# A change to a kernel

A Trainium2 kernel in raw Bass. Each change is traced through the code before it is run; then its result is given, and at the end why.

## The inputs

The reference program's inputs, by name, type and shape:

~~~text
L0_attn_x: float32 [2, 4096, 256]
L0_attn_f_in_proj: float32 [1024, 256]
L0_attn_f_conv_w: float32 [512, 1, 4]
L0_attn_f_conv_b: float32 [512]
L0_attn_f_x_proj: float32 [96, 512]
L0_attn_f_dt_w: float32 [512, 64]
L0_attn_f_dt_b: float32 [512]
L0_attn_f_A_log: float32 [512, 16]
L0_attn_f_D: float32 [512]
L0_attn_f_out_proj: float32 [256, 512]
L0_attn_b_in_proj: float32 [1024, 256]
L0_attn_b_conv_w: float32 [512, 1, 4]
L0_attn_b_conv_b: float32 [512]
L0_attn_b_x_proj: float32 [96, 512]
L0_attn_b_dt_w: float32 [512, 64]
L0_attn_b_dt_b: float32 [512]
L0_attn_b_A_log: float32 [512, 16]
L0_attn_b_D: float32 [512]
L0_attn_b_out_proj: float32 [256, 512]
L0_attn_ln_g: float32 [256]
L0_attn_ln_b: float32 [256]
L0_ffn_w1_w: float32 [1024, 256]
L0_ffn_w1_s: float32 [1024]
L0_ffn_w2_w: float32 [1024, 256]
L0_ffn_w2_s: float32 [1024]
L0_ffn_h1_w: float32 [1024, 1024]
L0_ffn_h1_s: float32 [1024]
L0_ffn_h2_w: float32 [1024, 1024]
L0_ffn_h2_s: float32 [1024]
L0_ffn_w3_w: float32 [256, 1024]
L0_ffn_w3_s: float32 [256]
L0_c: float32 [2, 256]
L0_wmod: float32 [256, 1536]
~~~

## The kernel

This version passes the check below. Parts that the changes do not touch are left out, as marked.

~~~python
from contextlib import ExitStack
import concourse.bass as bass
from concourse import mybir
F32 = mybir.dt.float32
F32R = mybir.dt.float32r
BF16 = mybir.dt.bfloat16
I32 = mybir.dt.int32
ALU = mybir.AluOpType
ACT = mybir.ActivationFunctionType
P = 128
BATCH, SEQ, DM = 2, 4096, 256
DI, DS, DCONV, DTR, DH = 512, 16, 4, 64, 1024
LNK = 7
T = 512
# ... lines 15 to 18 left out
TS = T // P
KM = DM // P
KI = DI // P
KH = DH // P
HALO = DCONV - 1
B0 = DTR
# ... lines 25 to 28 left out
NU = 2 * DS
J_LN, J_X, J_CONV, J_B, J_DT, J_Z = (0, 1), (2, 3, 4, 5), (6, 7, 8, 9), 10, (11, 12, 13, 14), (15, 16, 17, 18)
# ... lines 31 to 35 left out
AT_B, AT_C = 28, 36
NFB = 2
BANK = (0, 1, 0, 1, 0, 1, 0, 1, 0, 1, 1, 1, 1, 0, 1, 0, 1, 0, 1, 1, 0, 1, 0, 0, 0, 0, 0, 0)
START = {J_B: AT_B, J_C: AT_C, **{j: g for jobs, gs in AT.items() for j, g in zip(jobs, gs)}}
FIRST_Z = (56, 58, 51, 37)
FIRST_START = {**START, **dict(zip(J_Z, FIRST_Z))}
# ... lines 42 to 45 left out
FRONT = tuple(j for j in START if j not in TAIL and j not in MID)
NDA = 3
NH, NDBX = 8, 4
# ... lines 49 to 51 left out
A_UNITS = tuple(A_FIRST + A_STEP * i for i in range(NA))
B_UNITS = tuple(k for k in range(NU) if k not in A_UNITS)
NBU, NDG, DIAG = len(B_UNITS), 2, T + 1
D_UNITS = tuple(k for k in range(NU) if k not in P_UNITS)
ND, NP = len(D_UNITS), len(P_UNITS)
ACT_LAG, DVE_LAG = 3, 2
# ... lines 58 to 60 left out
AT_EXP = (51, 56)
AT_LNP = (51, 58)
NORM_STAT, NORM_AGGR, RSTD_S = 4, 5, 8
AT_XD = (13, 16, 18, 21)
ADD_S = (29, 0)
U_S = (30, 10)
BP = 4
NB = NU // BP
SINIT = 2
# ... lines 70 to 80 stand in the diff
    def __init__(self, ps, c, d):
        self.ps, self.c, self.d = ps, c, d
        self.batch = d % BATCH
        self.step = c + d // BATCH if isinstance(c, int) else c + (d // BATCH)
    def go(self, k):
        if isinstance(self.c, int):
            n = self.number() + k
            return Chunk(n // NCH, n % NCH // BATCH, n % BATCH)
        return Chunk(self.ps, self.c, self.d + k)
    def number(self):
        return NCH * self.ps + BATCH * self.c + self.d if isinstance(self.c, int) else None
    def first(self):
        return self.number() == 0
# ... lines 94 to 104 left out
def wait(eng, sem, value):
    if not (isinstance(value, int) and value <= 0):
        eng.wait_ge(sem, value)
def adaln_mamba_ffn(nc, a, out, yb_dram, yf_dram, xn_dram, b_dram, w_raw):
# ... lines 109 to 113 left out
    with ExitStack() as ctx:
        def sem(name):
            return ctx.enter_context(nc.semaphore(name))
        def sbuf(c, name, shape, dt=F32):
            return c.enter_context(nc.sbuf_tensor(name, shape, dt))
        bank = [ctx.enter_context(nc.psum_tensor(f"bank{i}", [P, T], F32)) for i in range(8)]
# ... lines 120 to 124 left out
        fcol = sbuf(ctx, "fcol", [P, 4, KH])
        any_odd = sbuf(ctx, "any_odd", [1, 1], I32)
# ... lines 127 to 129 left out
        with ExitStack() as early:
            passes = {n: sbuf(early, n, shape) for n, shape in (
                ("w_in", [P, KM, 2 * DI]), ("diag", [P, KI * DCONV, P]), ("dt0", [P, KI, T]), ("u0", [P, KI, T]),
                ("xx", [P, BATCH, TS, DM]), ("hT", [P, KM, T]), ("xpre", [P, KI, T + HALO]))}
# ... lines 134 to 142 left out
        sbuf(ctx, "rest", [P, KI, HALO])
        S = {n: sem(n) for n in SEM_NAMES}
        J = Join(S, x1, base, jx, jy, xn2, gain, norm_c, stat2, mvj, mv2)
        d_dram = nc.dram_tensor("d_dram", (BATCH, NA, P * DIAG), F32, kind="Internal").ap()
        c_dram = nc.dram_tensor("c_dram", (BATCH, DS, T), F32, kind="Internal").ap()
        mamba(nc, a, bank, ident, cols, mod, gain, norm_c, fcol, any_odd, passes, w1, w2, J, x_v, yb_v, yf_v, xn_v, b_dram,
              c_dram, d_dram, w_raw, S)
# ... lines 150 to 156 stand in the diff
    "c_fill", "d_zero", "d_init", "d_st", "d_in0", "d_in1", "a_fill", "weigh_d", "weigh_p", "turned", "skip", "y_turned", "y_evac",
    "y_out", "xn_in", "xn_out",
]
class Join:
    FJN, FLN = 10, 5
    def __init__(self, S, x1, base, jx, jy, xn, gain, norm_c, stat, mvj, mv):
        self.S, self.x1, self.base, self.jx, self.jy, self.xn = S, x1, base, jx, jy, xn
# ... lines 164 to 172 left out
    def make_base(self, dve, ch, step):
        S, q, base = self.S, ch.batch, self.base
# ... lines 175 to 177 left out
        if step == 1:
            dve.wait_ge(S["join"], ch.at(self.FJN, 1))
            dve.wait_ge(S["jx_in"], ch.at(16, 16))
            dve.tensor_tensor(base[:, :, :], base[:, :, :], self.jx[:, :, :], ALU.add).then_inc(S["join"], 1)
        if step == 2:
            dve.wait_ge(S["join"], ch.at(self.FJN, 2))
            dve.tensor_tensor(base[:, :, :], base[:, :, :], self.gains(2, q, TS), ALU.add).then_inc(S["join"], 1)
    def join(self, dve, ch, step):
        S, q, x1, mvj, stat = self.S, ch.batch, self.x1, self.mvj, self.stat
        if step == 0:
            dve.wait_ge(S["yf_in"], ch.at(16, 16))
            dve.sem_inc(S["go"], 1)
            dve.wait_ge(S["yb_in"], ch.at(16, 16))
            dve.sem_inc(S["go"], 1)
            dve.wait_ge(S["join"], ch.at(self.FJN, 3))
            dve.tensor_tensor(x1[:, q, :, :], x1[:, q, :, :], self.jy[:, :, :], ALU.add).then_inc(S["join"], 1)
        if step == 1:
# ... lines 195 to 199 left out
            dve.sem_inc(S["go"], 1)
# ... lines 201 to 204 left out
            dve.tensor_scalar(mvj[:, :, 2], mvj[:, :, 1], 1 / 16, EPS, ALU.mult, ALU.add).then_inc(S["join"], 1)
# ... lines 206 to 217 left out
    def norm(self, dve, ch, step, xn_free):
        S, q, x1, mv, stat = self.S, ch.batch, self.x1, self.mv, self.stat
        if step == 0:
            dve.wait_ge(S["join"], ch.at(self.FJN, self.FJN))
            dve.sem_inc(S["go"], 1)
            wait(dve, S["ln2"], ch.at(self.FLN, -1))
# ... lines 224 to 227 left out
            dve.sem_inc(S["go"], 1)
# ... lines 229 to 238 left out
    def powers(self, pool, ch):
        S, mvj, mv, norm_c = self.S, self.mvj, self.mv, self.norm_c
# ... lines 241 to 243 left out
        pool.tensor_tensor(mv[:, :, 3], mv[:, :, 1], norm_c[:, 0, :], ALU.add).then_inc(S["ln2"], 1)
# ... lines 245 to 248 left out
class Gains:
    BRANCH, FFN = 13, 8
    def __init__(self, pool, S, done):
        self.pool, self.S, self.n = pool, S, done
    def step(self, ins):
        self.n += 1
        ins.then_inc(self.S["gain_p"], 1)
        self.pool.wait_ge(self.S["gain_p"], self.n)
# ... lines 257 to 279 left out
def mamba(nc, a, bank, ident, cols, mod, gain, norm_c, fcol, any_odd, passes, w1, w2, J, x_v, yb_v, yf_v, xn_v, b_dram,
          c_dram, d_dram, w_raw, S):
    FB, DA, CB, YB = bank[0:2], bank[2:5], bank[5], bank[6:8]
    fill, drain = [S[f"fill{i}"] for i in range(NFB)], [S[f"drain{i}"] for i in range(NFB)]
    b_in, c_in, d_in = (S["b_in0"], S["b_in1"]), (S["c_in0"], S["c_in1"]), (S["d_in0"], S["d_in1"])
    PASS = ("b_", "f_")
    HW = 2 * P
    with ExitStack() as c:
# ... lines 288 to 299 left out
        xD = sb("xD", [P, KI, T])
# ... lines 301 to 307 left out
        uT = sb("uT", [P, TS, HW])
        dg = sb("dg", [P, NDG, TS, P])
        one_r = c.enter_context(nc.sbuf_tensor("m_one_r", [P, 1], BF16))
        odd_sum = sb("odd_sum", [1, 1])
        dbB = sb("dbB", [P, T])
        Ct = sb("Ct", [P, BATCH, TS, 2 * DS])
        Bs = sb("Bs", [P, 2, BP, T])
        Cs = sb("Cs", [P, 2, T])
        dBx = sb("dBx", [P, NDBX, 2, T])
        h = sb("h", [P, NH, 2, T])
        state = sb("state", [P, BATCH, NU, 2])
        acc = sb("acc", [P, TS, HW])
        ysb = sb("ysb", [P, TS, DM])
# ... lines 321 to 354 left out
        def wait_drained(eng, ch, i):
            b, k = job(ch, i)
            eng.wait_ge(drain[b], k + 1)
        def wait_free(eng, ch, i):
            b, k = job(ch, i)
            wait(eng, drain[b], k)
# ... lines 361 to 371 left out
        def weighed(k):
            return sum(j < k for j in (P_UNITS if k in P_UNITS else D_UNITS))
        def made(k):
            return sum(j < k for j in B_UNITS) if k >= 0 else sum(j < k + NU for j in B_UNITS) - NBU
        def dbx_ring(ch, k):
            return ch.at(NBU, made(k))
        pieces = []
        for name in FFN_WEIGHTS:
            rows_p = PIECE // a[name].shape[1] * P
# ... lines 381 to 396 stand in the diff
            if k == 1:
                return dt0[:, j, :]
# ... lines 399 to 404 left out
        def _(sp):
# ... lines 406 to 408 left out
            def load_out(ps):
                sp.dma_start(w_out[:, :, :], a[PASS[ps] + "out_projT"].rearrange("(k p) n -> p k n", p=P)
                             ).then_inc(S["w_out"], 16)
            def load_x(ch):
                if rev(ch):
                    wait(sp, S["ln"], ch.at(LNK, 0))
                    sp.dma_start(xy[:, :, :], x_v[ch.batch, ch.time(True)]).then_inc(S["x_in"], 16)
# ... lines 416 to 418 left out
                    sp.sem_inc(S["go"], 1)
                    sp.wait_ge(S["xn_out"], 16 * NCH)
                sp.sem_inc(S["go"], 1)
                sp.dma_start(xn[:, :, :], xn_v[ch.batch, ch.time(False)]).then_inc(S["xn_in"], 16)
            def store_xn(ch):
                sp.wait_ge(S["ln"], ch.at(LNK, 7))
                sp.dma_start(xn_v[ch.batch, ch.time(True)], xn[:, :, :]).then_inc(S["xn_out"], 16)
            def store_b(ch):
                wait_drained(sp, ch, J_B)
                sp.dma_start(b_dram[ch.batch], dbB[B0:B0 + DS, :]).then_inc(S["b_st"], 16)
                sp.dma_start(c_dram[ch.batch], dbB[B0 + DS:B0 + 2 * DS, :]).then_inc(S["b_st"], 16)
            def store_diagonals(ch):
                wait_drained(sp, ch, J_B)
                if ch.first():
                    sp.sem_inc(S["go"], 1)
                    sp.wait_ge(S["d_init"], 16 * BATCH * NA)
                s = B0 + A_FIRST - DS
                by_diagonal = d_dram[ch.batch].rearrange("i (p w) -> i p w", w=DIAG)
                for n in range(TS):
                    sp.dma_start(by_diagonal[:, :, n * P], dbB[s:s + A_STEP * (NA - 1) + 1:A_STEP, n * P:(n + 1) * P],
                                 allow_slow_non_contiguous=True).then_inc(S["d_st"], 16)
            def load_b(ch, j):
                wait(sp, S["dbx"], ch.at(NBU, made(BP * (j - 1))))
                if j == 0:
                    sp.sem_inc(S["go"], 1)
                    sp.wait_ge(S["b_st"], ch.at(32, 32))
                s = BP * j % DS
                sp.dma_start(Bs[:, j % 2, :, :], b_dram[ch.batch, s:s + BP, :].partition_broadcast(P)
                             ).then_inc(b_in[j % 2], 16)
            def load_c(ch, n):
                i = ch.at(NP, n)
                wait(sp, S["weigh_p"], i - 1)
                if n == 0:
                    sp.sem_inc(S["go"], 1)
                    sp.wait_ge(S["b_st"], ch.at(32, 32))
                sp.dma_start(Cs[:, i % 2, :], c_dram[ch.batch, P_UNITS[n] % DS, :].partition_broadcast(P)
                             ).then_inc(c_in[i % 2], 16)
            def load_d(ch, i):
                n = ch.at(NA, i)
                wait(sp, S["a_fill"], 2 * (n - NDG + 1))
                if i == 0:
                    sp.sem_inc(S["go"], 1)
                    sp.wait_ge(S["d_st"], ch.at(64, 64))
                sp.dma_start(dg[:, n % NDG, :, :], d_dram[ch.batch, i, 0:P * T].rearrange("(p t c) -> p t c", t=TS, c=P)
                             ).then_inc(d_in[n % NDG], 16)
            def store_y(ch):
                wait_drained(sp, ch, J_OUT[0])
                sp.sem_inc(S["go"], 1)
                wait_drained(sp, ch, J_OUT[1])
                y_v = yb_v if rev(ch) else yf_v
                sp.dma_start(y_v[ch.batch, ch.time(rev(ch))], ysb[:, :, :]).then_inc(S["y_out"], 16)
            def prologue(ch):
# ... lines 471 to 473 left out
                load_x(ch)
                for k in range(KM):
# ... lines 476 to 507 stand in the diff
                wait_filled(sp, ch, J_Z[-1])
                sp.sem_inc(S["go"], 1)
                sp.wait_ge(S["dbx"], ch.at(NBU, 0))
                sp.sem_inc(S["go"], 1)
# ... lines 512 to 515 left out
                for i, name in enumerate(("ln_g", "ln_b", "w3_s")):
                    sp.dma_start(lng[:, i, :], a[name].partition_broadcast(P)).then_inc(S["lng_in"], 16)
# ... lines 518 to 520 left out
                sp.wait_ge(S["w_raw"], 16 * sum(w.shape[0] // RAW_ROWS for w in w_raw.values()))
# ... lines 522 to 524 left out
            def body(ch):
                if ch.last():
                    wait_filled(sp, ch, J_Z[-1])
                    load_front(1)
                if ch.ps == 1 and ch.number() == NCH + 1:
                    wait_filled(sp, ch.go(-2), J_OUT[1])
# ... lines 531 to 538 stand in the diff
                    load_ffn(ch)
                load_b(ch, 2)
# ... lines 541 to 548 stand in the diff
                if norms(ch, 2):
                    store_xn(ch.go(2))
                load_c(ch, 7)
                load_b(ch, 6)
                if has(ch, 1):
                    store_b(ch.go(1))
                load_d(ch, 2)
                load_c(ch, 8)
                load_c(ch, 9)
                load_d(ch, 3)
                load_b(ch, 7)
# ... lines 560 to 563 left out
                load_d(ch, 4)
                if has(ch, 1):
                    store_diagonals(ch.go(1))
                    load_b(ch.go(1), 0)
                    load_b(ch.go(1), 1)
# ... lines 569 to 572 left out
        def _(pe):
# ... lines 574 to 584 left out
            def front(ch, g):
                q = ch.batch
# ... lines 587 to 594 left out
                for m in range(KI):
# ... lines 596 to 613 left out
                    if g == AT_DT[m]:
                        if m == 0:
                            wait_drained(pe, ch, J_B)
# ... lines 617 to 623 left out
                if g == AT_C:
                    rows = B0 + 2 * DS
                    wait_drained(pe, ch, J_B)
# ... lines 627 to 643 left out
            def fill_a(ch, g):
                for i, k in enumerate(A_UNITS):
# ... lines 646 to 653 left out
                    pe.wait_ge(S["scan"], tile - NDA + 1)
# ... lines 655 to 677 left out
            def spread_c(ch, k):
# ... lines 679 to 683 left out
                wait(pe, S["weigh_d"], ch.at(ND, n))
                s = DS + k % DS
                for t in range(TS):
                    mm = pe.matmul(CB[:, t * P:(t + 1) * P], Ct[:, ch.batch, t, s:s + 1].broadcast_to((P, P)), ident[:, :],
                                   start=True, stop=True, is_transpose=True)
                mm.then_inc(S["c_fill"], 1)
            def turn_h(ch, k, b):
                s = k % DS
                if b == 0:
                    if s == 0:
                        wait(pe, S["y_evac"], ch.at(4, 2 * (k // DS)))
# ... lines 695 to 698 left out
                for t in range(2):
                    for m in range(2):
                        o = t * HW + m * P
                        tok = (2 * b + t) * P
                        mm = pe.matmul(YB[b][:, o:o + P], h[:, k % NH, m, tok:tok + P], ident[:, :],
# ... lines 704 to 707 left out
            def turn_skip(ch, half):
                pe.wait_ge(S["skip"], ch.at(KI, 2 * half + 2))
                for t in range(TS):
                    for m in range(2):
                        o = t % 2 * HW + m * P
                        mm = pe.matmul(YB[t // 2][:, o:o + P], xD[:, 2 * half + m, t * P:(t + 1) * P], ident[:, :],
                                       start=False, stop=True, is_transpose=True, skip_group_check=True)
                mm.then_inc(S["y_turned"], 1)
            def body(ch):
                for k in range(NU):
                    spread = unit(ch, k - W_LAG)
# ... lines 719 to 724 stand in the diff
                            turn_h(*done, b)
                            if b == 1 and done[1] % DS == DS - 1:
                                turn_skip(done[0], done[1] // DS)
# ... lines 728 to 737 left out
            def sum_odd(n):
                for i in (2 * n, 2 * n + 1):
                    pe.wait_ge(S["p_ne"], i + 1)
                    for o in (0, T):
                        mm = pe.matmul(YB[1][0:1, :], one_r[:, :], flags(i)[:, o:o + T], start=(i == 0 and o == 0),
                                       stop=(i == 2 * NPIECE - 1 and o == T))
                    mm.then_inc(S["p_sum"], 1)
            def prologue(ch):
                pe.wait_ge(S["const"], 5)
                pe.sem_inc(S["go"], 1)
                pe.wait_ge(S["silu_c"], 1)
                pe.sem_inc(S["go"], 1)
                pe.wait_ge(S["wm_in"], 32)
                for j in range(4):
                    for k in range(KM):
                        mm = pe.matmul(YB[0][:, 2 * j:2 * j + 2], wm_first(k)[:, j * P:(j + 1) * P], cs[:, k, :],
                                       start=(k == 0), stop=(k == KM - 1))
# ... lines 755 to 762 stand in the diff
                    k = g - at
                    if not 0 <= k < KM:
# ... lines 765 to 769 left out
                            pe.sem_inc(S["go"], 1)
# ... lines 771 to 796 left out
        def _(act):
            def front(ch, g):
                q = ch.batch
                cv = cols[:, ch.ps, :]
# ... lines 801 to 813 stand in the diff
                for k in range(KM):
                    if g == AT_LN[k]:
                        if ch.first() and k == 0:
                            act.wait_ge(S["mod"], 2)
                            act.sem_inc(S["go"], 1)
# ... lines 819 to 822 left out
                for m in range(KI):
                    if g == AT_X[m] + KM - 1:
                        if m == 0:
                            wait(act, S["halo"], ch.at(2, -2))
# ... lines 827 to 831 left out
                        if m == KI - 1:
                            for i in (KI - 2, KI - 1):
# ... lines 834 to 837 left out
                    if g == AT_CONV[m] + DCONV - 1:
                        wait_filled(act, ch, J_CONV[m])
                        b = BANK[J_CONV[m]]
# ... lines 841 to 846 stand in the diff
                if g == AT_B + KI - 1:
                    wait(act, S["b_st"], ch.at(32, 0))
                    if not ch.first():
                        act.sem_inc(S["go"], 1)
                        act.wait_ge(S["d_st"], ch.at(64, 0))
                    rows = B0 + 2 * DS
                    wait_filled(act, ch, J_B)
                    act.copy(dbB[0:rows, :], FB[BANK[J_B]][0:rows, :]).then_inc(drain[BANK[J_B]], 1)
                if g == AT_C:
                    rows = B0 + 2 * DS
                    wait(act, S["c_fill"], ch.at(ND, -ND))
                    wait_filled(act, ch, J_C)
                    turned = FB[BANK[J_C]][:, 0:TS * rows].rearrange("p (t s) -> p t s", s=rows)
                    act.copy(Ct[:, q, :, :], turned[:, :, B0:]).then_inc(drain[BANK[J_C]], 1)
                for m in range(KI):
# ... lines 862 to 867 left out
            def xi_silu(ch, g):
                for half in range(2):
                    if g == AT_XI[half]:
                        if half == 0:
                            wait(act, S["u_ready"], ch.at(2, 0))
# ... lines 873 to 875 left out
                        act.activation(xi[:, m:m + 2, :], u[ch.batch][:, m:m + 2, :], ACT.Silu).then_inc(S["xi"], 1)
            def scale_skip(ch, g):
                for m in range(KI):
                    if g == AT_XD[m]:
                        if m == 0:
                            act.wait_ge(S["xi"], ch.at(2, 2))
                            act.sem_inc(S["go"], 1)
                            wait(act, S["y_turned"], ch.at(2, 0))
                        col = COL_D + m
                        act.activation(xD[:, m, :], xi[:, m, :], ACT.Copy, scale=cols[:, ch.ps, col:col + 1]
# ... lines 886 to 903 left out
                    act.sem_inc(S["go"], 1)
                    wait_filled(act, before[0], J_Y[before[1] + 1])
                    act.sem_inc(S["go"], 1)
# ... lines 907 to 910 left out
            def tail(ch, g):
                for i in range(2):
                    if g == AT_OUT[i] + 3 + ACT_LAG:
                        if i == 0:
                            wait(act, S["y_out"], ch.at(16, 0))
# ... lines 916 to 919 left out
            def norm_x(ch):
                wait(act, S["xn_out"], ch.at(16, 0))
                if not ch.first():
                    act.sem_inc(S["go"], 1)
                    wait_filled(act, ch.go(-1), J_LN[1])
                    act.sem_inc(S["go"], 1)
# ... lines 926 to 929 left out
            def decay(ch, k):
                j, m = divmod(k, 2)
                half, s = divmod(j, DS)
                if s == 0 and m == 0:
                    if ch.first() and half == 0:
                        act.wait_ge(S["a_cols"], 3)
                        act.sem_inc(S["go"], 1)
                    act.wait_ge(S["dt_done"], ch.at(2, half + 1))
                if j in A_UNITS:
                    if m == 0:
                        act.wait_ge(S["turned"], ch.at(NU, j - NH + 1))
                    out = h[:, j % NH, m, :]
                else:
                    wait(act, S["scan"], ch.at(STEPS, k - NDA + 1))
                    out = DA[ch.at(STEPS, k) % NDA][:, :]
                m += 2 * half
                col = COL_A + m * DS + s
                act.activation(out, dt[ch.batch][:, m, :], ACT.Exp, scale=cols[:, ch.ps, col:col + 1]
                               ).then_inc(S["da"], 1)
            def keep_uT(ch, k):
                for m in range(2):
                    if k == AT_UT[m] + ACT_LAG:
                        wait_filled(act, ch, J_UT[m])
                        wait(act, S["a_fill"], ch.at(2 * NA, 0))
                        b = BANK[J_UT[m]]
                        act.copy(uT[:, :, m * P:(m + 1) * P], FB[b][:, :].rearrange("p (t n) -> p t n", n=P)
                                 ).then_inc(drain[b], 1)
            def rows(g):
                for e, at in enumerate(AT_ROWS):
                    if g != at + KM - 1 + ACT_LAG:
# ... lines 960 to 972 left out
                    ins.then_inc(drain[R_BANK], 1)
            copies = [(w_raw[name][r:r + RAW_ROWS], a[name][r:r + RAW_ROWS]) for name in w_raw
# ... lines 975 to 981 stand in the diff
                        evacuate(ch.go(-1), 1)
                    keep_uT(ch, k)
# ... lines 984 to 996 left out
                        if old:
                            keep_state(old[0], old[1] // 2)
# ... lines 999 to 1008 stand in the diff
                act.activation(cs[:, :, :], ct[:, :, :], ACT.Silu).then_inc(S["silu_c"], 1)
                norm_x(ch)
                act.wait_ge(S["cols_in"], 32)
# ... lines 1012 to 1019 stand in the diff
                        for d in range(2):
                            act.activation(cols[:, d, COL_A:], cols[:, d, COL_A:], ACT.Exp).then_inc(S["a_cols"], 1)
                        act.wait_ge(S["a_cols"], 2)
                        act.activation(cols[:, :, COL_A:], cols[:, :, COL_A:], ACT.Copy, scale=-1.0).then_inc(S["a_cols"], 1)
            def flush(ch):
                keep_state(ch, DS - 1)
# ... lines 1026 to 1030 left out
        def _(pool):
            def norm(ch):
                pool.wait_ge(S["ln"], ch.at(LNK, 2))
                pool.tensor_tensor(mv[:, :, 2], mv[:, :, 1], norm_c[:, 0, :], ALU.add).then_inc(S["ln"], 1)
# ... lines 1035 to 1040 left out
            def add_dt(ch, half):
                q = ch.batch
# ... lines 1043 to 1045 left out
                    pool.sem_inc(S["go"], 1)
                pool.wait_ge(S["sp_ln"], ch.at(2, half + 1))
                pool.tensor_tensor(dt[q][:, m, :], dt[q][:, m, :], u[q][:, m, :], ALU.add).then_inc(S["dt_done"], 1)
            def make_u(ch, half):
                q = ch.batch
# ... lines 1051 to 1053 left out
            def weigh_b(ch, k):
                if k not in B_UNITS:
                    return
                half, s = divmod(k, DS)
                m = slice(2 * half, 2 * half + 2)
                if k == next(i for i in B_UNITS if i // BP == k // BP):
                    j = k // BP
# ... lines 1061 to 1069 stand in the diff
                pool.tensor_tensor(dBx[:, dbx_ring(ch, k) % NDBX, :, :], u[ch.batch][:, m, :],
                                   Bs[:, k // BP % 2, k % BP, :].unsqueeze(1).broadcast_to((P, 2, T)),
                                   ALU.mult).then_inc(S["dbx"], 1)
            def weigh_c(ch, k):
# ... lines 1074 to 1077 left out
                pool.wait_ge(S["save"], ch.at(DS, k // 2 + 1))
# ... lines 1079 to 1081 left out
            def make_diag(k):
                if k == 0:
                    wait_drained(pool, Chunk(0, NC - 1, 1), J_CONV[-1])
                    pool.sem_inc(S["go"], 1)
                for i in range(DCONV * k, DCONV * k + DCONV):
                    ins = pool.tensor_scalar(diag[:, i, :], ident[:, :], cols[:, 1, COL_CW + i:COL_CW + i + 1], None, ALU.mult)
                if i == KI * DCONV - 1:
                    ins.then_inc(S["init"], 1)
            def body(ch):
                for k in range(NU):
                    weigh_b(ch, k)
                    old = unit(ch, k - W_LAG)
                    if old:
# ... lines 1095 to 1101 stand in the diff
                    if k == ADD_S[0] and has(ch, 1):
                        add_dt(ch.go(1), 0)
                    if norms(ch, 2) and k == RSTD_S:
# ... lines 1105 to 1107 left out
            def prologue(ch):
# ... lines 1109 to 1114 left out
                pool.affine_select(out=ident[:, :], in_=ident[:, :], compare_op=ALU.not_equal, fill=1.0, base=0,
# ... lines 1116 to 1120 left out
            def flush(ch):
                for k in range(NU - W_LAG, NU):
                    weigh_c(ch, k)
                pool.wait_ge(S["skip"], ch.at(KI, KI))
                pool.sem_inc(S["go"], 1)
                pool.wait_ge(S["lng_in"], 64)
                pool.sem_inc(S["go"], 1)
# ... lines 1128 to 1134 left out
        def _(dve):
            def norm(ch, slot):
                if slot == NORM_STAT:
                    dve.wait_ge(S["x_in"], ch.at(16, 16))
                    wait(dve, S["ln"], ch.at(LNK, 0))
# ... lines 1140 to 1144 left out
                    dve.sem_inc(S["go"], 1)
# ... lines 1146 to 1148 left out
            def gate(ch, g, m):
                q = ch.batch
# ... lines 1151 to 1155 left out
            def scan(ch, k, m):
                q = ch.batch
                i = 2 * k + m
                if m == 0:
                    wait(dve, S["turned"], ch.at(NU, k - NH + 1))
                    if k in B_UNITS:
# ... lines 1162 to 1168 stand in the diff
                o, da = h[:, k % NH, m, flip(ch)], DA[ch.at(STEPS, i) % NDA][:, flip(ch)]
                if k in A_UNITS:
                    dve.wait_ge(S["a_fill"], ch.at(2 * NA, 2 * A_UNITS.index(k) + m + 1))
                    decays, share = o, da
                else:
                    decays, share = da, dBx[:, dbx_ring(ch, k) % NDBX, m, flip(ch)]
                dve.tensor_tensor_scan(o, decays, share, initial, ALU.mult, ALU.add).then_inc(S["scan"], 1)
            def weigh_c(ch, k):
                if k not in D_UNITS:
                    return
                dve.wait_ge(S["save"], ch.at(DS, k // 2 + 1))
# ... lines 1180 to 1182 left out
            def body(ch):
                for k in range(NU):
                    for m in range(2):
                        g = 2 * k + m
                        scan(ch, k, m)
                        if has(ch, -1):
                            for i in (2, 3):
# ... lines 1190 to 1205 stand in the diff
                dve.memset(one_r[:, :], 1.0).then_inc(S["odd"], 1)
                for s in range(NU):
                    norm(ch, s)
                dve.wait_ge(S["cols_in"], 32)
                for k in range(KI * DCONV):
                    ins = dve.tensor_scalar(diag[:, k, :], ident[:, :], cols[:, 0, COL_CW + k:COL_CW + k + 1], None, ALU.mult)
                ins.then_inc(S["init"], 1)
                dve.wait_ge(S["mod_mm"], 1)
# ... lines 1214 to 1220 stand in the diff
                            for b in range(BATCH):
                                last = dve.tensor_scalar(cbc[:, k, b, :], ident[:, :], 0.0, cs[:, k, b:b + 1], ALU.mult, ALU.add)
                        last.then_inc(S["bcast_c"], 1)
# ... lines 1224 to 1235 stand in the diff
                x1_first = Chunk(0, 0, 0)
                J.join(dve, x1_first, 0)
                J.join(dve, x1_first, 1)
# ... lines 1239 to 1246 left out
def ffn(nc, a, sem, sbuf, bank, ident, mod, gain, fcol, any_odd, w1, w2, hT, ot, J, w_raw, SM, x_v, xn_v, yb_v, yf_v, out_v):
# ... lines 1248 to 1254 left out
    with ExitStack() as c:
# ... lines 1256 to 1265 left out
        S = {n: c.enter_context(nc.semaphore("f_" + n)) for n in
             ("go", "fin", "o_out", "hi", "lo",
              *(f"w_in{i}" for i in range(len(weights))),
              *(f"fill{i}" for i in range(NBK)), *(f"drain{i}" for i in range(NBK)))}
# ... lines 1270 to 1273 left out
        def job(ch, i):
            if F_LN <= i < F_LN + KM:
                i = i - F_LN - KM if ch.first() else i - FJOBS
# ... lines 1277 to 1288 left out
        def wait_drained(eng, ch, i):
            b, k = job(ch, i)
            eng.wait_ge(drain[b], k + 1)
        def wait_free(eng, ch, i):
            b, k = job(ch, i)
            wait(eng, drain[b], k)
# ... lines 1295 to 1298 left out
        def _(sp):
            def load_base(ch):
                wait(sp, S["join"], ch.at(FJN, 0))
                J.load_base(sp, (ch.batch, ch.time(False)), xn_v, x_v)
            def load_y(ch):
                if ch.number() >= BATCH:
                    sp.wait_ge(S["fin"], ch.go(-BATCH).at(2, 2))
                    sp.sem_inc(S["go"], 1)
                wait(sp, S["join"], ch.at(FJN, 4 - FJN))
                J.load_y(sp, (ch.batch, ch.time(False)), yf_v, yb_v)
            def body(ch):
# ... lines 1310 to 1314 left out
                sp.sem_inc(S["go"], 1)
                sp.dma_start(out_v[ch.batch, ch.time(False)], ot[:, :, :]).then_inc(S["o_out"], 16)
            load_base(Chunk(0, 0, 1))
            for i, name in enumerate(("ln_g", "ln_b", "w3_s")):
                sp.dma_start(ot[:, i, :], a[name].partition_broadcast(P)).then_inc(SM["lng_in"], 16)
# ... lines 1320 to 1326 left out
        def _(pe):
# ... lines 1328 to 1355 left out
                        pe.sem_inc(S["go"], 1)
                        pe.wait_ge(SM["w2_in"], 16)
                        pe.sem_inc(S["go"], 1)
# ... lines 1359 to 1384 left out
            odd = pe.value_load(any_odd[:, :])
# ... lines 1386 to 1390 left out
        def _(act):
            def evacuate(ch, i, j, dst, func, **args):
# ... lines 1393 to 1395 left out
                wait(act, S["lo"], tile(ch, j) + 1 - XR)
# ... lines 1397 to 1402 left out
            def body(ch):
# ... lines 1404 to 1406 left out
                for m in range(KH):
# ... lines 1408 to 1414 left out
                    act.activation(s1[:, m % 2, :], bank[b][:, :], ACT.Silu, scale=fcol[:, 0, m:m + 1]).then_inc(drain[b], 1)
# ... lines 1416 to 1427 left out
        def _(pool):
            pool.wait_ge(SM["lng_in"], 64 + 48)
            for k in range(KM):
                pool.sem_inc(S["go"], 1)
# ... lines 1432 to 1440 left out
        def _(dve):
# ... lines 1442 to 1453 left out
            def body(ch):
                q = ch.batch
                for m in range(KH + 1):
                    if m < KH:
# ... lines 1458 to 1461 left out
                        wait(dve, S["lo"], tile(ch, X_12 + m) + 1 - XR)
# ... lines 1463 to 1467 left out
                for m in range(KH):
                    rest(ch, X_H1 + m, F_H1 + m, gb[:, :, m, :])
                    if ch.first() and m == 0:
                        dve.wait_ge(SM["gain_p"], 2 * Gains.BRANCH)
                        for step in range(3):
                            J.make_base(dve, ch.go(1), step)
                    elif not ch.last():
                        first = 1 if ch.first() else 0
# ... lines 1476 to 1483 left out
                if ch.first():
                    dve.wait_ge(SM["gain_p"], 2 * (Gains.BRANCH + Gains.FFN))
                    dve.sem_inc(S["go"], 1)
                for i in range(2):
# ... lines 1488 to 1490 left out
                    wait(dve, S["o_out"], ch.at(16, 0))
# ... lines 1492 to 1494 left out
                    dve.tensor_tensor(o, o, x1[:, q, 2 * i:2 * i + 2, :], ALU.add).then_inc(S["fin"], 1)
# ... lines 1496 to 1529 left out
    b = nc.dram_tensor("b_dram", (BATCH, DS, T), F32, kind="Internal").ap()
# ... lines 1531 to 1535 left out
~~~

## The check

Each version is built for the chip and then run in the instruction-level simulator with its race detector on. The run must end, and the outputs must be finite and agree with the reference within bounds. A version can fail by a data race, a semaphore race, a deadlock, NaN or inf, wrong values, a read of memory that it has not written, or a refusal by the build. The simulator fills memory that was never written with NaN and refuses most reads of bytes that still belong to an earlier tile. The race detector takes semaphore waits and drains, with what follows from them, as order. Queue order serves between TensorE's matmuls and transposes, except in the row-tile case below; on another engine it does not order a compute instruction's write after an earlier compute instruction's read, whatever the distance. It also counts as data races, when nothing orders them, two engines on one PSUM bank and 32-partition quadrant, reads included; two matmuls from different row tiles of one tiling mode into one bank and quadrant; and two Pool instructions in which different Q7 cores both read or both write the same 16 partitions, the cores being counted from each operand's start partition. A wait on an engine's compute instruction covers its earlier compute instructions. Most reads of SBUF or PSUM bytes last written under another tensor's name are refused, padding included.

## Change 1, to the kernel above

~~~diff
--- before.py
+++ after.py
@@ -70,11 +70,15 @@
 FFN_WEIGHTS = ("w1T", "w2T", "h1T", "h2T", "w3T")
 PIECE, HALF = 2 * DH, DH
 NPIECE = sum(k * n for k, n in ((DM, DH), (DM, DH), (DH, DH), (DH, DH), (DH, DM))) // (P * PIECE)
-PBUF = (0, 1, 2, 3, 4, 5, 0, 1, 2, 3, 0)
-P_HELD = tuple(max((k for k in range(n) if PBUF[k] == PBUF[n]), default=None) for n in range(NPIECE))
-CAST_AT = (4, 7, 9, 13, 17, 22, 30, 35, 38, 40, 43)
-SUM_AT = (10, 10, 18, 18, 27, 28, 33, 36, 41, 43, 48)
-XN1_AT, A_AT = 28, 50
+P_Z, P_B, P_H, P_DT, P_U, P_XD = (0, 1), (2, 3), (4, 5, 6, 7), 8, 9, 10
+NROUND = 3
+CAST_AT = {0: 6, 1: 15, 2: 16, 3: 20, 4: 27, 5: 32, 9: 53, 10: 59}
+SUM_AT = (35, 35, 35, 35, 39, 41, 45, 50, 60)
+LATE_ODD, ODD_UNIT = {0: 9, 2: 10}, 4
+LATE_SUM = {2: 9, 3: 10}
+XN1_AT, A_AT, B_LOAD_AT, DECAY_AT = 53, 40, 39, 46
+FIRST_EXP, FIRST_LNP = (39, 56), (39, 58)
+FIRST_ADD = 2
 SA, CA, GA, SB_, CB_, GB = range(6)
 RAW_ROWS = 128
 class Chunk:
@@ -150,7 +154,7 @@
         ffn(nc, a, sem, sbuf, bank, ident, mod, gain, fcol, any_odd, w1, w2, hT2, ot, J, w_raw, S, x_v, xn_v, yb_v, yf_v, out_v)
 SEM_NAMES = [
     "w_raw", "ct_in", "cols_in", "wm_in", "lng_in", "wm2_in", "const", "silu_c", "bcast_c", "mod_mm", "mod", "a_cols",
-    *(f"p_in{i}" for i in range(6)), "p_cast", "p_ne", "p_sum", "odd", "gain_p",
+    *(f"p_in{i}" for i in range(11)), "p_cast", "p_ne", "p_sum", "odd", "gain_p",
     "w1_in", "w2_in", "yf_in", "yb_in", "jn_in", "jx_in", "join", "ln2",
     "w_in", "w_out", "init", "go", "x_in", "ln", "fill0", "fill1", "drain0", "drain1", "halo", "xi", "z",
     "sp_exp", "sp_ln", "dt_done", "u_ready", "b_st", "b_in0", "b_in1", "c_in0", "c_in1", "da", "dbx", "scan", "save",
@@ -381,16 +385,20 @@
             for r in range(0, a[name].shape[0], rows_p):
                 pieces.append(a[name][r:r + rows_p].rearrange("(p k) n -> p (k n)", p=P))
         def piece(n):
-            b = PBUF[n]
-            if b < 4:
-                return h[:, 2 * b:2 * b + 2, :, :].rearrange("p a b t -> p (a b t)")
-            return Bs[:, b - 4, :, :].rearrange("p s t -> p (s t)")
+            if n in P_H:
+                b = 2 * P_H.index(n)
+                return h[:, b:b + 2, :, :].rearrange("p a b t -> p (a b t)")
+            if n in P_B:
+                return Bs[:, P_B.index(n), :, :].rearrange("p s t -> p (s t)")
+            if n in P_Z:
+                return z[:, P_Z.index(n), :, :].rearrange("p k t -> p (k t)")
+            return {P_DT: dt[1], P_U: u[1], P_XD: xD}[n][:, :, :].rearrange("p k t -> p (k t)")
         def half_piece(i):
             return piece(i // 2)[:, i % 2 * HALF:(i % 2 + 1) * HALF]
         def flags(i):
             return half_piece(i).bitcast(BF16)[:, 0:HALF]
         def rounded(i):
-            return dBx[:, i % NDBX, :, :].rearrange("p b t -> p (b t)").bitcast(F32R)
+            return (ysb, acc, uT)[i % NROUND][:, :, :].rearrange("p s n -> p (s n)").bitcast(F32R)
         def wm_first(k):
             return (u[1], xD)[k][:, 0, :]
         def wm(k, j):
@@ -476,32 +484,23 @@
                     sp.dma_start(wm_first(k), a["wmod"][k * P:(k + 1) * P, 0:T]).then_inc(S["wm_in"], 16)
                 load_front(0)
                 def load_piece(n):
-                    if P_HELD[n] is not None:
-                        sp.wait_ge(S["p_sum"], 2 * P_HELD[n] + 2)
-                    sp.dma_start(piece(n), pieces[n]).then_inc(S[f"p_in{PBUF[n]}"], 16)
+                    if n == P_U:
+                        sp.wait_ge(S["mod_mm"], 1)
+                    sp.dma_start(piece(n), pieces[n]).then_inc(S[f"p_in{n}"], 16)
                 for n in range(3):
                     load_piece(n)
                 load_x(ch.go(1))
                 for n in range(3, 6):
                     load_piece(n)
                 store_xn(ch)
-                load_out(0)
-                sp.dma_start(fcol[:, :, :], a["ffn_cols"]).then_inc(S["lng_in"], 16)
+                for n in range(6, NPIECE):
+                    load_piece(n)
+            def zero_diagonals():
                 sp.wait_ge(S["d_zero"], 1)
                 for b in range(BATCH):
                     for i in range(NA):
                         sp.dma_start(d_dram[b, i, 0:P * T].rearrange("(p t c) -> p t c", t=TS, c=P), dg[:, 0, :, :]
                                      ).then_inc(S["d_init"], 16)
-                for n in range(6, 10):
-                    load_piece(n)
-                store_xn(ch.go(1))
-                load_piece(10)
-                store_b(ch)
-                store_diagonals(ch)
-                for j in range(2):
-                    sp.wait_ge(S["p_sum"], 2 * PBUF.index(4 + j) + 2)
-                    sp.sem_inc(S["go"], 1)
-                    load_b(ch, j)
             def load_ffn(ch):
                 wait_filled(sp, ch, J_Z[-2])
                 sp.sem_inc(S["go"], 1)
@@ -531,8 +530,14 @@
                     load_out(1)
                 load_c(ch, 0)
                 load_c(ch, 1)
-                load_d(ch, 0)
-                load_d(ch, 1)
+                if ch.first():
+                    zero_diagonals()
+                    store_xn(ch.go(1))
+                    load_out(0)
+                    sp.dma_start(fcol[:, :, :], a["ffn_cols"]).then_inc(S["lng_in"], 16)
+                else:
+                    load_d(ch, 0)
+                    load_d(ch, 1)
                 if has(ch, 2):
                     load_x(ch.go(2))
                 if not has(ch, 1):
@@ -541,8 +546,13 @@
                 load_c(ch, 2)
                 load_b(ch, 3)
                 load_c(ch, 3)
+                if ch.first():
+                    store_diagonals(ch)
                 load_c(ch, 4)
                 load_b(ch, 4)
+                if ch.first():
+                    load_d(ch, 0)
+                    load_d(ch, 1)
                 load_c(ch, 5)
                 load_b(ch, 5)
                 load_c(ch, 6)
@@ -719,6 +729,8 @@
                     if spread:
                         spread_c(*spread)
                     done = unit(ch, k - T_LAG)
+                    if ch.first() and k in LATE_SUM:
+                        sum_odd(LATE_SUM[k])
                     for b in range(2):
                         fill_a(ch, 2 * k + b)
                         if done:
@@ -755,8 +767,8 @@
                 mm.then_inc(S["mod_mm"], 1)
                 for g in range(STEPS):
                     front(ch, g)
-                    for n in range(NPIECE):
-                        if g == SUM_AT[n]:
+                    for n, at in enumerate(SUM_AT):
+                        if g == at:
                             sum_odd(n)
             def rows(g):
                 for e, at in enumerate(AT_ROWS):
@@ -801,13 +813,13 @@
                 for half in range(2):
                     m = 2 * half
                     o = u[q][:, m:m + 2, :]
-                    if g == AT_EXP[half]:
+                    if g == (FIRST_EXP if ch.first() else AT_EXP)[half]:
                         if half == 0:
                             act.preload_act_table_set("natural_log_exp_and_others")
                         for i in (m, m + 1):
                             wait_drained(act, ch, J_DT[i])
                         act.activation(o, o, ACT.Exp, scale=-1.0).then_inc(S["sp_exp"], 1)
-                    if g == AT_LNP[half]:
+                    if g == (FIRST_LNP if ch.first() else AT_LNP)[half]:
                         act.wait_ge(S["sp_exp"], ch.at(2, half + 1))
                         act.activation(o, o, ACT.Ln, bias=1.0).then_inc(S["sp_ln"], 1)
                 g -= ACT_LAG
@@ -841,6 +853,9 @@
                         act.activation(u[q][:, m, :], FB[b][:, :], ACT.Identity,
                                        bias=cv[:, COL_CB + m:COL_CB + m + 1]).then_inc(drain[b], 1)
                     if g == (FIRST_Z if ch.first() else AT_Z)[m] + KM - 1:
+                        if ch.first() and m == FIRST_Z.index(min(FIRST_Z)):
+                            act.wait_ge(S["p_sum"], 2 * P_Z[-1] + 2)
+                            act.sem_inc(S["go"], 1)
                         wait_filled(act, ch, J_Z[m])
                         b = BANK[J_Z[m]]
                         act.copy(z[:, q, m, :], FB[b][:, :]).then_inc(drain[b], 1)
@@ -975,7 +990,8 @@
                       for r in range(0, a[name].shape[0], RAW_ROWS)]
             def body(ch):
                 for k in range(STEPS):
-                    decay(ch, k)
+                    if not ch.first() or k >= NDA:
+                        decay(ch, k)
                     if ch.first() and k % 2 == 0 and k // 2 < len(copies):
                         act.dma_start(*copies[k // 2]).then_inc(S["w_raw"], 16)
                     if k == EVAC[1] and has(ch, -1):
@@ -999,10 +1015,13 @@
                     if k == AT_XN and norms(ch, 2):
                         norm_x(ch.go(2))
             def round_piece(n):
-                act.wait_ge(S[f"p_in{PBUF[n]}"], 16 * (sum(b == PBUF[n] for b in PBUF[:n]) + 1))
+                act.wait_ge(S[f"p_in{n}"], 16)
                 for i in (2 * n, 2 * n + 1):
                     act.sem_inc(S["go"], 1)
-                    wait(act, S["p_ne"], i + 1 - NDBX)
+                    wait(act, S["p_ne"], i + 1 - NROUND)
+                    if n > 1 and n - 1 not in CAST_AT:
+                        act.sem_inc(S["go"], 1)
+                        act.wait_ge(S["p_cast"], 2 * n)
                     act.copy(rounded(i), half_piece(i)).then_inc(S["p_cast"], 1)
             def prologue(ch):
                 act.wait_ge(S["ct_in"], 16)
@@ -1012,8 +1031,23 @@
                 for g in range(STEPS):
                     front(ch, g)
                     xi_silu(ch, g)
-                    if g in CAST_AT:
-                        round_piece(CAST_AT.index(g))
+                    for n, at in CAST_AT.items():
+                        if g == at:
+                            round_piece(n)
+                    if g == AT_B + KI - 1 + ACT_LAG:
+                        wait_drained(act, ch, J_B)
+                        act.dma_start(b_dram[ch.batch], dbB[B0:B0 + DS, :]).then_inc(S["b_st"], 16)
+                        act.dma_start(c_dram[ch.batch], dbB[B0 + DS:B0 + 2 * DS, :]).then_inc(S["b_st"], 16)
+                    if g == B_LOAD_AT:
+                        act.wait_ge(S["p_sum"], 2 * P_B[-1] + 2)
+                        act.sem_inc(S["go"], 1)
+                        act.wait_ge(S["b_st"], 32)
+                        for j in range(2):
+                            act.dma_start(Bs[:, j, :, :], b_dram[ch.batch, BP * j:BP * j + BP, :].partition_broadcast(P)
+                                          ).then_inc(b_in[j], 16)
+                    if g == DECAY_AT:
+                        for k in range(NDA):
+                            decay(ch, k)
                     if g == XN1_AT:
                         norm_x(ch.go(1))
                     if g == A_AT:
@@ -1061,9 +1095,6 @@
                     pool.wait_ge(b_in[j % 2], ch.at(8 * NB, 16 * (j // 2) + 16))
                 if s == 0:
                     pool.wait_ge(S["u_ready"], ch.at(2, half + 1))
-                if ch.first() and k < NDBX:
-                    pool.sem_inc(S["go"], 1)
-                    pool.wait_ge(S["p_ne"], 2 * NPIECE)
                 held = unit(ch, B_UNITS[made(k) - NDBX] - (NU if made(k) < NDBX else 0))
                 if held:
                     pool.wait_ge(S["scan"], held[0].at(STEPS, 2 * held[1] + 2))
@@ -1095,7 +1126,7 @@
                         weigh_c(*old)
                     if ch.last() and k < KI:
                         make_diag(k)
-                    if k == ADD_S[1]:
+                    if k == (FIRST_ADD if ch.first() else ADD_S[1]):
                         add_dt(ch, 1)
                     if k == U_S[1]:
                         make_u(ch, 1)
@@ -1162,7 +1193,7 @@
                         dve.wait_ge(S["dbx"], dbx_ring(ch, k) + 1)
                 if ch.first() and i == 0:
                     dve.sem_inc(S["go"], 1)
-                    dve.wait_ge(S["p_sum"], 2 * NPIECE)
+                    dve.wait_ge(S["p_sum"], 2 * P_H[-1] + 2)
                     dve.sem_inc(S["go"], 1)
                 dve.wait_ge(S["da"], ch.at(STEPS, i + 1))
                 initial = 0.0 if ch.opens() else state[:, q, k, m:m + 1]
@@ -1190,16 +1221,33 @@
                                 gate(ch.go(-1), g, i)
                         for i in range(2):
                             gate(ch, g, i)
+                    if ch.first() and k in LATE_ODD:
+                        find_odd(LATE_ODD[k])
+                    if ch.first() and k == ODD_UNIT:
+                        any_rounded()
                     old = unit(ch, k - W_LAG)
                     if old:
                         weigh_c(*old)
                     if norms(ch, 2):
                         norm(ch.go(2), k)
             def find_odd(n):
+                if n not in CAST_AT:
+                    dve.wait_ge(S[f"p_in{n}"], 16)
+                    for i in (2 * n, 2 * n + 1):
+                        dve.sem_inc(S["go"], 1)
+                        dve.wait_ge(S["p_ne"], i + 1 - NROUND)
+                        dve.tensor_copy(rounded(i), half_piece(i)).then_inc(S["p_cast"], 1)
                 for i in (2 * n, 2 * n + 1):
                     dve.wait_ge(S["p_cast"], i + 1)
                     w = half_piece(i)
                     dve.tensor_tensor(flags(i), w, rounded(i).bitcast(F32), ALU.not_equal).then_inc(S["p_ne"], 1)
+            def any_rounded():
+                dve.wait_ge(S["p_sum"], 2 * NPIECE)
+                dve.tensor_reduce(odd_sum[:, :], YB[1][0:1, :], mybir.AxisListType.X, ALU.add).then_inc(S["odd"], 1)
+                dve.wait_ge(S["odd"], 2)
+                dve.tensor_scalar(odd_sum[:, :], odd_sum[:, :], 0.0, None, ALU.not_equal).then_inc(S["odd"], 1)
+                dve.wait_ge(S["odd"], 3)
+                dve.tensor_copy(any_odd[:, :], odd_sum[:, :]).then_inc(S["odd"], 1)
             def prologue(ch):
                 dve.memset(no_halo[:, :, :], 0.0).then_inc(S["init"], 1)
                 dve.wait_ge(S["const"], 5)
@@ -1214,7 +1262,7 @@
                 dve.tensor_copy(mod[:, 0:4, :], YB[0][:, 0:8].rearrange("p (j b) -> p j b", b=BATCH)).then_inc(S["mod"], 1)
                 dve.wait_ge(S["mod"], 1)
                 dve.tensor_scalar(mod[:, 2:4, :], mod[:, 2:4, :], 1.0, None, ALU.add).then_inc(S["mod"], 1)
-                for n in range(NPIECE):
+                for n in range(NPIECE - len(LATE_ODD)):
                     find_odd(n)
                     if n == 2:
                         for k in range(KM):
@@ -1224,12 +1272,6 @@
                     if n == 3:
                         for s in range(NU):
                             norm(ch.go(1), s)
-                dve.wait_ge(S["p_sum"], 2 * NPIECE)
-                dve.tensor_reduce(odd_sum[:, :], YB[1][0:1, :], mybir.AxisListType.X, ALU.add).then_inc(S["odd"], 1)
-                dve.wait_ge(S["odd"], 2)
-                dve.tensor_scalar(odd_sum[:, :], odd_sum[:, :], 0.0, None, ALU.not_equal).then_inc(S["odd"], 1)
-                dve.wait_ge(S["odd"], 3)
-                dve.tensor_copy(any_odd[:, :], odd_sum[:, :]).then_inc(S["odd"], 1)
             def flush(ch):
                 for k in range(NU - W_LAG, NU):
                     weigh_c(ch, k)
~~~

### Trace

1. The hunks, in order.
 - Constants: `PBUF` becomes eleven homes; `SUM_AT`, `CAST_AT` and the late tables change.
 - `p_in` grows to 11 semaphores.
 - `piece` now covers `z`, `Bs`, `h`, `dt[1]`, `u[1]`, `xD`; `rounded` uses `(ysb, acc, uT)`.
 - SP prologue: `load_piece` waits only for `P_U`; `load_out`, `fcol`, diagonals, first `load_b` and the stores other than `store_xn(ch)` leave it.
 - SP body: these return for the first chunk, except the B stores and loads.
 - PE: `LATE_SUM` in the body, new `SUM_AT` in the prologue.
 - ACT: `FIRST_EXP`, `FIRST_LNP`, a `p_sum` wait before `z`, three early decays, `round_piece` waits, B DMAs.
 - Pool: the `p_ne` wait goes; `FIRST_ADD` is 2.
 - DVE: `find_odd` rounds pieces 6 to 8; 9 and 10 move to units 0 and 2; `any_rounded` to unit 4.

2. Shapes. `z[:, b]` is 4*512 = 2048 columns = `PIECE`; `dt[1]`, `u[1]`, `xD` and `Bs[:, j]` are the same. `ysb`, `acc` and `uT` are each 4*256 = 1024 = `HALF`. `tensor_copy` and `act.copy` into an F32R view of SBUF use a write port both engines have. No memory is added.

3. Can loads overwrite the modulation weights? `wm_first` reads `u[1]` and `xD`. Piece 9 follows `sp.wait_ge(S["mod_mm"], 1)`, and piece 10 follows it on SP. That increment sits on the last matmul of the group, so both reads are finished.

4. Is `p_cast` ambiguous, with ACT and DVE both raising it? ACT makes 1 to 12 (pieces 0 to 5). DVE reaches piece 6 only after waiting `p_cast` 12 in `find_odd(5)`, then makes 13 to 18. ACT for piece 9 has `n - 1 = 8` outside `CAST_AT`, so it waits `2 * n` = 18 and then makes 19 to 22. The owners never overlap.

5. Rounded ring. i=0 to 2 need nothing; i=12 reuses slot 0 and waits `p_ne` 10, covering i=9; i=21 waits 19, covering i=18. DVE at i=12 and 13 needs 10 and 11, which `find_odd(5)` produced up to 12. For piece 7, i=15 needs 13, already made by piece 6. The ring holds.

6. Does ACT hang at g=59? i=21 needs `p_ne` 19, raised by DVE's `find_odd(9)` after the unit 0 scans. Those need `da` 1 and 2, `p_sum` 16 and `dbx` 1. `da` 1 to 3 come at g=46. `p_sum` 16 comes from PE at g=50 with pieces 6 and 7, made in DVE's prologue. `dbx` needs Pool and `b_in[0]`, loaded by ACT at 39. None needs ACT beyond 59. Unit 1 needs `da` 4, by which time ACT is free. `if not ch.first() or k >= NDA` prevents a repeated decay.

7. PE at g=35 sums pieces 0 to 3, needing casts at ACT g=6, 15, 16 and 20. ACT at 39 asks for `p_sum` 8 and at 41 for 4, both from that step. Piece 4 at 39 needs ACT 27; piece 5 at 41 needs ACT 32. The chain runs forward. `FIRST_EXP` at 39 needs the first two DT drains issued earlier; the `AT` table is left out, so this is not settled by print.

8. Early decay. `A_AT` = 40 precedes `DECAY_AT` = 46, so `a_cols` 3 is reachable. `dt_done` 1 follows Pool's `add_dt(ch, 0)`, needing `sp_ln` 1 from g=39; its surrounding Pool lines are left out. The DA wait is on scan values of 0 or less and drops out.

9. B path. The drain of J_B is at lagged g=31, ACT step 34; the stores follow in that step after `wait_drained`. ACT waits `b_st` 32 before loading. SP's `load_b(ch, 2)` has no `b_st` wait, but waits `dbx` 4, which follows Pool's `b_in` wait and hence ACT's `b_st` wait. `load_c(ch, 0)` waits `b_st` itself. The Trainium skill's DMA page says two DMAs are ordered only by the completion semaphore, and each pair here has one.

10. Diagonals. `zero_diagonals` reads `dg[:, 0]`; `store_diagonals` waits `d_init` for all; `load_d` waits `d_st` 64 afterwards. Since `B0 + A_FIRST - DS` addresses the C rows, A units lie at 16 or later. Only `load_c` to 4 and `load_b` to 4 (`dbx` 12) come earlier on SP, so no evident cycle arises. In `mamba`, `lng_in` still totals 64.

11. Reused buffers. `z` for the first chunk is written after `p_sum` 4, `h` after 16, `Bs` after 8. `u[1]` conv writes come after a PE fill queued behind `sum_odd(9)` at k=2, assuming conv starts after the two LN and four X jobs. `xD` is written at `AT_XD[0]` = 13: the decay there (unit 6, not an A unit) waits scan 11, which DVE issues after `any_rounded` in unit 4, which waited `p_sum` 22. `uT` is refilled only after `make_u` at Pool slot 10, long after `rounded(20)` is read at unit 2. Closed.

12. Removed Pool wait on `p_ne`: it guarded `dBx` as the rounding ring, and `dBx` no longer holds rounded data.

13. YB[1] now carries the sum into the body. PE adds pieces 9 and 10 at k=2 and 3, and DVE reads at unit 4. Can `turn_h` for unit 0 write YB[1] first? Weighing unit 0 on DVE comes at k = `W_LAG`, placed after `any_rounded` within an iteration. With `W_LAG` of at least 4, a wait on that weighing would cover the reduce. `W_LAG`, `T_LAG` and `turn_h`'s wait lines are left out, so the printed code neither proves nor breaks it. A collision would be a PSUM bank race.

14. Weighing. Semaphore ownership, ring waits and reused homes close by named lines; no printed line yields a cycle. The riskiest new access is DVE's `tensor_reduce` of `YB[1]`, expected to be ordered by the weighing that `turn_h` awaits. The forecast is a pass, with a bank race as the leading alternative and a hang from the DT drains behind it.

Verdict before the run: it passes the check (chance of passing: 70 in 100).

### Result

The version passed the check. It also gave the right result on a Trainium2 chip.

## Why change 1 passed

A near version deadlocked:

~~~text
DeadlockException: Deadlock detected!
simulate(): machine quiescent with 21 timeline(s) still parked — deadlock:
  core 0 I-101: parked on SemWait { wait: SyncWait { sync_type: semaphore, id: 170, ant_name: Some("weigh_p"), wait_mode: sem_ge_imm, wait_value: Some(1), wait_reg: None }, receive_overhead_ns: 0 }
  core 0 I-21835: parked on SemWait { wait: SyncWait { sync_type: semaphore, id: 124, ant_name: Some("p_ne"), wait_mode: sem_ge_imm, wait_value: Some(19), wait_reg: None }, receive_overhead_ns: 8 }
[cut]
~~~

From that version to this one:

~~~diff
--- before.py
+++ after.py
@@ -75,5 +75,5 @@
 CAST_AT = {0: 6, 1: 15, 2: 16, 3: 20, 4: 27, 5: 32, 9: 53, 10: 59}
 SUM_AT = (35, 35, 35, 35, 39, 41, 45, 50, 60)
-LATE_ODD, ODD_UNIT = {1: 9, 2: 10}, 4
+LATE_ODD, ODD_UNIT = {0: 9, 2: 10}, 4
 LATE_SUM = {2: 9, 3: 10}
 XN1_AT, A_AT, B_LOAD_AT, DECAY_AT = 53, 40, 39, 46
~~~

The easiest place to break was `LATE_ODD`, which sets the unit after whose scans DVE runs `find_odd(9)`. In the ACT prologue, piece 10 rounds i = 20 and 21; `wait(act, S["p_ne"], i + 1 - NROUND)` asks for 18, then 19. The prologue's `find_odd` calls for pieces 0 to 8 give only 18; number 19 is the first comparison of piece 9.

Here `LATE_ODD` is `{0: 9, 2: 10}`, so `find_odd(9)` follows only the scans of unit 0. They need `da` 1 and 2, and ACT has already issued three decays at `DECAY_AT` = 46, before rounding piece 10 at 59. ACT then goes on to the body.

In the near version, `{1: 9, 2: 10}` put the comparison behind the scans of unit 1, the second of which waits `da` 4. That decay is k = 3, issued only in ACT's body because the prologue's loop at `DECAY_AT` is `for k in range(NDA)`. ACT held `p_ne` 19 while DVE held `da` 4: a cycle. The message prints a `p_ne` 19 wait without its engine; ACT's i = 21 and PE's `sum_odd(9)` at i = 18 both ask for that value, and either way the first comparison of piece 9 never came. The DVE wait is cut, so that half is likely. The `weigh_p` 1 wait is likely SP's `load_c(ch, 2)`, a consequence. The rule, in-order queues with unmet semaphore waits, follows from the code and the message.

The trace in hindsight. Step 6 decided it: unit 0 needs only `da` 1 and 2, unit 1 needs `da` 4, and i = 21 needs `p_ne` 19. Step 14 instead named the `YB[1]` reduce as the riskiest access.

Step 10 is false at "addresses the C rows": with `A_FIRST` at least `DS`, `B0 + A_FIRST - DS` starts in `dbB[B0:B0 + DS]`, the B rows. Its "Only load_c to 4 and load_b to 4" is also false: `store_xn(ch.go(1))`, with its `ln` wait, and `load_out(0)` also come earlier on SP.

Steps 7, 8, 11 and 13 rested on left-out lines. The passing run settles their doubts for the simulator: the DT drains cause no hang, and the reduce makes no reported bank race.

To carry over. When work is split between a prologue and a body on several engines, check that each wait left in one engine's prologue is met by instructions whose own waits, and the waits queued ahead of them on their engine, need nothing from the body of the engine that waits in its prologue. Here that meant counting `da` against the three early decays.
